# A change to a kernel

A Trainium2 kernel in Tile for eight cores. Each change is traced through the code before it is run; then its result is given, and at the end why.

## The inputs

From the reference program:

~~~python
kernel_name = 'mk_sandwich_d1_jaxref_r4_ddaa05'
_drawn_inputs = setup_float32
def setup_float32(seed: int=0):
    np.random.seed(seed)
    _w = jnp.asarray
    def _L0_attn_setup():
        import jax, jax.numpy as jnp
        import numpy as np
        import math
        D_MODEL = 512
        N_HEADS = 16
        D_HEAD = 128
        BATCH = 2
        SEQ = 512
        key = jax.random.key(0)
        ks = jax.random.split(key, 5)
        std = 0.02
        x = jax.random.normal(ks[0], (BATCH, SEQ, D_MODEL), dtype=jnp.float32)
        W_Q = std * jax.random.normal(ks[1], (N_HEADS, D_HEAD, D_MODEL), dtype=jnp.float32)
        W_K = std * jax.random.normal(ks[2], (N_HEADS, D_HEAD, D_MODEL), dtype=jnp.float32)
        W_V = std * jax.random.normal(ks[3], (N_HEADS, D_HEAD, D_MODEL), dtype=jnp.float32)
        W_O = std * jax.random.normal(ks[4], (N_HEADS, D_MODEL, D_HEAD), dtype=jnp.float32)
        return {'x': x, 'W_Q': W_Q, 'W_K': W_K, 'W_V': W_V, 'W_O': W_O}
    _L0_attn_in = _L0_attn_setup()
    def _L0_ffn_setup():
        import jax, jax.numpy as jnp
        import numpy as np
        D_MODEL = 512
        HIDDEN = int(2 * D_MODEL * 4 / 3)
        def ternary_quant(w):
            s = jnp.mean(jnp.abs(w))
            q = jnp.clip(jnp.round(w / s), -1.0, 1.0) * s
            return w + jax.lax.stop_gradient(q - w)
        key = jax.random.key(0)
        k0, k1, k2, k3 = jax.random.split(key, 4)
        x = jax.random.normal(k0, (4, 1024, D_MODEL), dtype=jnp.float32)
        std_in = 1.0 / np.sqrt(D_MODEL)
        std_h = 1.0 / np.sqrt(HIDDEN)
        w1 = jax.random.uniform(k1, (HIDDEN, D_MODEL), jnp.float32, -std_in, std_in)
        w3 = jax.random.uniform(k2, (HIDDEN, D_MODEL), jnp.float32, -std_in, std_in)
        w2 = jax.random.uniform(k3, (D_MODEL, HIDDEN), jnp.float32, -std_h, std_h)
        return {'x': x, 'w1': w1, 'w3': w3, 'w2': w2}
    _L0_ffn_in = _L0_ffn_setup()
    _d = {'L0_attn_x': _L0_attn_in['x'], 'L0_attn_W_Q': _L0_attn_in['W_Q'], 'L0_attn_W_K': _L0_attn_in['W_K'], 'L0_attn_W_V': _L0_attn_in['W_V'], 'L0_attn_W_O': _L0_attn_in['W_O'], 'L0_ffn_w1': _L0_ffn_in['w1'], 'L0_ffn_w3': _L0_ffn_in['w3'], 'L0_ffn_w2': _L0_ffn_in['w2']}
    _x0 = _d['L0_attn_x']
    _d['L0_attn_x'] = jax.random.normal(jax.random.fold_in(jax.random.key(0), 1), (2, 1024, 512), dtype=_x0.dtype)
    del _x0
    return _d
def setup_float32(seed=0):
    import zlib
    import numpy as np
    out = dict(_drawn_inputs(seed))
    spreads = {}
    factors = {}
    for name, (base, spread) in spreads.items():
        noise = np.random.default_rng([zlib.crc32(name.encode()), seed]).standard_normal(out[name].shape)
        drawn = base * np.exp(spread * noise) if base else spread * noise
        out[name] = jnp.asarray(drawn.astype(out[name].dtype))
    for name, factor in factors.items():
        out[name] = (out[name] * factor).astype(out[name].dtype)
    return out
def setup_inputs():
    return {k: jnp.asarray(v).astype(jnp.bfloat16) for k, v in setup_float32(0).items()}
~~~

## The kernel

This version passes the check below.

~~~python
import math
import ml_dtypes
import numpy as np
from concourse import bass, mybir
F32 = mybir.dt.float32
BF16 = mybir.dt.bfloat16
ALU = mybir.AluOpType
ACTF = mybir.ActivationFunctionType
AX = mybir.AxisListType
D = 512
S = 1024
HID = 1365
HPC = 4
GROUPS = [list(range(8))]
EPS = 1e-5
NCH = 11
CHUNKS = ((0, 512), (512, 256), (768, 256))
def input_shard_spec():
    heads = (("core_b", "hbm"), None, None)
    return {
        "L0_attn_W_Q": heads,
        "L0_attn_W_K": heads,
        "L0_attn_W_V": heads,
        "L0_attn_W_O": heads,
    }
def kernel(tc, ins, outs):
    nc = tc.nc
    out = outs[0]
    x_rows = ins["L0_attn_x"][:, :, :].flatten_outer_dims()
    wq, wk, wv, wo = (ins["L0_attn_W_" + n] for n in "QKVO")
    w1, w3, w2 = ins["L0_ffn_w1"], ins["L0_ffn_w3"], ins["L0_ffn_w2"]
    scale = 1.0 / math.sqrt(128)
    cst = np.zeros((128, 288), np.float32)
    cst[:, 0:128] = np.eye(128)
    for p in range(128):
        cst[p, 128 + (p // 64) * 16 + p % 16] = 1.0
    cst[:, 160:288] = np.triu(np.ones((128, 128)))
    ctable = nc.inline_tensor(cst.astype(ml_dtypes.bfloat16))
    mtab = np.ones((8, 48), np.float32)
    mtab[7, : 1360 - 1317] = 0.0
    mtable = nc.inline_tensor(mtab)
    with (
        tc.tile_pool(name="const", bufs=1) as cp,
        tc.tile_pool(name="work", bufs=2) as wp,
        tc.tile_pool(name="xnp", bufs=4) as xp,
        tc.tile_pool(name="small", bufs=8) as sp,
        tc.tile_pool(name="ps_s", bufs=3, space=bass.MemoryType.PSUM) as ps_s,
        tc.tile_pool(name="ps_z", bufs=2, space=bass.MemoryType.PSUM) as ps_z,
        tc.tile_pool(name="ps_m", bufs=3, space=bass.MemoryType.PSUM) as ps_m,
    ):
        cc_t = cp.tile([128, 288], BF16, name="cc_t")
        nc.sync.dma_start(out=cc_t[:], in_=ctable[:, :])
        ident = cc_t[:, 0:128]
        sel = cc_t[:, 128:160]
        tri = cc_t[:, 160:288]
        nat = {}
        def load_w(n, w, eng):
            tl = wp.tile([128, HPC, D], BF16, name="wnat")
            eng.dma_start(out=tl[:], in_=w[:, :, :].rearrange("h e d -> e h d"))
            nat[n] = tl
        load_w("q", wq, nc.sync)
        pid = nc.partition_id(engines=[mybir.EngineType.SP, mybir.EngineType.Activation])
        base = nc.snap((pid // 4) * 1024)
        xt2 = []
        for t2 in range(4):
            xx = cp.tile([128, 2, D], BF16, name=f"x{t2}")
            eng = nc.scalar if t2 % 2 == 0 else nc.sync
            eng.dma_start(out=xx[:], in_=x_rows[bass.ds(base + t2 * 256, 256), :].rearrange("(t p) d -> p t d", p=128))
            xt2.append(xx)
            if t2 == 1:
                load_w("k", wk, nc.sync)
        load_w("v", wv, nc.scalar)
        offA = nc.snap(pid * 176)
        offB = nc.s_assert_within(nc.snap(pid * 176 + 128 - (pid // 7) * 43), 0, HID - 48)
        nA = cp.tile([128, 2, D], BF16, name="nA")
        nB = cp.tile([48, 2, D], BF16, name="nB")
        for m, w in ((0, w1), (1, w3)):
            nc.sync.dma_start(out=nA[:, m], in_=w[bass.ds(offA, 128), :])
            nc.sync.dma_start(out=nB[:, m], in_=w[bass.ds(offB, 48), :])
        n2 = cp.tile([128, 4, 176], BF16, name="n2")
        with nc.allow_non_contiguous_dma("w2 column slices"):
            nc.sync.dma_start(out=n2[:, :, 0:128], in_=w2[:, bass.ds(offA, 128)].rearrange("(k p) r -> p k r", p=128))
            nc.sync.dma_start(out=n2[:, :, 128:176], in_=w2[:, bass.ds(offB, 48)].rearrange("(k p) r -> p k r", p=128))
            maskp = cp.tile([48, 1], F32, name="maskp")
            nc.sync.dma_start(out=maskp[:], in_=mtable[bass.ds(pid, 1), :].rearrange("o p -> p o"))
            maskf = cp.tile([128, 48], F32, name="maskf")
            nc.sync.dma_start(out=maskf[:], in_=mtable[bass.ds(pid, 1), :].to_broadcast([128, 48]))
        wonat = cp.tile([128, HPC, 4, 128], BF16, name="wonat")
        for h in range(HPC):
            nc.sync.dma_start(out=wonat[:, h], in_=wo[h, :, :].rearrange("(k p) e -> p k e", p=128))
        xo = []
        for c, (s0, w) in enumerate(CHUNKS):
            J = w // 128
            t_ = cp.tile([32 * J, D], BF16, name=f"xo{c}")
            for j in range(J):
                for b in range(2):
                    q = j * 32 + b * 16
                    nc.sync.dma_start(out=t_[q:q + 16, :],
                                      in_=x_rows[bass.ds(pid * 16 + (b * 1024 + s0 + j * 128), 16), :])
            xo.append(t_)
        ones32 = cp.tile([128, 128], F32, name="ones32")
        nc.vector.memset(ones32[:], 1.0)
        mhalf = cp.tile([128, 1], F32, name="mhalf")
        nc.vector.memset(mhalf[:], -0.5)
        eps_t = cp.tile([128, 1], F32, name="eps_t")
        nc.vector.memset(eps_t[:], EPS)
        def copy(i, o, a):
            if i % 2 == 0:
                nc.vector.tensor_copy(out=o, in_=a)
            else:
                nc.scalar.copy(out=o, in_=a)
        def stats(src, n=128):
            st = sp.tile([n, 6], F32, name="st")
            nc.vector.bn_stats(out=st[:], in_=src)
            mv = sp.tile([n, 2], F32, name="mv")
            nc.vector.bn_aggr(out=mv[:], in_=st[:])
            return mv
        def ln_stats(src, eps, n):
            mv = stats(src, n)
            rstd = sp.tile([n, 1], F32, name="rstd")
            nc.gpsimd.tensor_scalar(out=rstd[:], in0=mv[:, 1:2], scalar1=eps, scalar2=None, op0=ALU.add)
            nc.gpsimd.tensor_tensor(out=rstd[:], in0=rstd[:], in1=mhalf[0:n, :], op=ALU.pow)
            return mv, rstd
        xnT = cp.tile([128, 4, S], BF16, name="xnT")
        wT = {n: cp.tile([128, 4, D], BF16, name=f"w{n}T") for n in "qkv"}
        def weight_T(n):
            for k in range(4):
                pt = ps_m.tile([128, 4, 128], BF16, name="pm")
                for h in range(HPC):
                    nc.tensor.transpose(pt[:, h], nat[n][:, h, k * 128:(k + 1) * 128], ident)
                copy(k, wT[n][:, k, :], pt[:].rearrange("p h e -> p (h e)"))
        def x_pair(t2):
            xx = xt2[t2]
            mv = sp.tile([128, 2, 2], F32, name="mv2")
            for i in range(2):
                st = sp.tile([128, 6], F32, name="st")
                nc.vector.bn_stats(out=st[:], in_=xx[:, i])
                nc.vector.bn_aggr(out=mv[:, i], in_=st[:])
            rstd = sp.tile([128, 2], F32, name="rstd2")
            nc.gpsimd.tensor_scalar(out=rstd[:], in0=mv[:, :, 1], scalar1=EPS, scalar2=None, op0=ALU.add)
            nc.gpsimd.tensor_tensor(out=rstd[:], in0=rstd[:], in1=mhalf[:, 0:1].to_broadcast([128, 2]), op=ALU.pow)
            for i in range(2):
                t = t2 * 2 + i
                xn = xp.tile([128, D], BF16, name="xn")
                eng = nc.vector if i == 0 else nc.gpsimd
                eng.tensor_scalar(out=xn[:], in0=xx[:, i], scalar1=mv[:, i, 0:1], scalar2=rstd[:, i:i + 1],
                                  op0=ALU.subtract, op1=ALU.mult)
                pt = ps_m.tile([128, 4, 128], BF16, name="pm")
                for k in range(4):
                    nc.tensor.transpose(pt[:, k], xn[:, k * 128:(k + 1) * 128], ident)
                copy(1, xnT[:, :, t * 128:(t + 1) * 128], pt[:])
        qT = cp.tile([128, HPC, S], BF16, name="qT")
        kT = cp.tile([128, HPC, S], BF16, name="kT")
        v_sb = cp.tile([128, 8, HPC, 129], BF16, name="v_sb")
        nc.gpsimd.memset(v_sb[:, :, :, 128:129], 1.0)
        def project_qk(c, who):
            for h in range(HPC):
                for i, (n, dst) in enumerate((("q", qT), ("k", kT))):
                    p = ps_m.tile([128, 512], F32, name="pm")
                    for k in range(4):
                        nc.tensor.matmul(p[:], lhsT=wT[n][:, k, h * 128:(h + 1) * 128],
                                         rhs=xnT[:, k, c * 512:(c + 1) * 512], start=(k == 0), stop=(k == 3))
                    copy(i * who, dst[:, h, c * 512:(c + 1) * 512], p[:])
        def project_v(t, who):
            p = ps_m.tile([128, 4, 128], F32, name="pm")
            for k in range(4):
                nc.tensor.matmul(p[:].rearrange("p h e -> p (h e)"), lhsT=xnT[:, k, t * 128:(t + 1) * 128],
                                 rhs=wT["v"][:, k, :], start=(k == 0), stop=(k == 3))
            copy(who, v_sb[:, t, :, 0:128], p[:])
        woT = cp.tile([128, HPC, D], BF16, name="woT")
        def out_weight_T():
            for h in range(HPC):
                pt = ps_m.tile([128, 4, 128], BF16, name="pm")
                for k in range(4):
                    nc.tensor.transpose(pt[:, k], wonat[:, h, k], ident)
                copy(0, woT[:, h, :], pt[:].rearrange("p k d -> p (k d)"))
        zT = cp.tile([128, HPC, S], BF16, name="zT")
        lbuf = cp.tile([128, 8, HPC], F32, name="lbuf")
        def attend(c):
            s0, w = CHUNKS[c]
            J = w // 128
            mb = s0 // 128
            nm = mb + J
            segs, banks, off = {}, [], 0
            order = list(range(mb)) + [mb + j for j in range(J)]
            if J == 4:
                order = list(range(mb)) + [mb, mb + 1, mb + 3, mb + 2]
            cur, used = [], 0
            for m in order:
                st = max(0, (m - mb) * 128)
                width = w - st
                if used + width > 512:
                    banks.append((cur, off, used))
                    off, cur, used = off + used, [], 0
                cur.append((m, st, used, width))
                segs[m] = (off + used, st)
                used += width
            banks.append((cur, off, used))
            total = off + used
            zn = wp.tile([128, J, HPC, 128], BF16, name="zn")
            for h in range(HPC):
                pT = wp.tile([128, total], BF16, name="pT")
                for cur, off, used in banks:
                    sc = ps_s.tile([128, 512], F32, name="sc")
                    for m, st, o, width in cur:
                        nc.tensor.matmul(sc[:, o:o + width], lhsT=kT[:, h, m * 128:(m + 1) * 128],
                                         rhs=qT[:, h, s0 + st:s0 + w], start=True, stop=True)
                    nc.scalar.activation(out=pT[:, off:off + used], in_=sc[:, 0:used], func=ACTF.Exp, scale=scale)
                    for m, st, o, width in cur:
                        if m >= mb:
                            d = pT[:, off + o:off + o + 128]
                            nc.vector.tensor_tensor(out=d, in0=d, in1=tri, op=ALU.mult)
                for jp in range(J // 2):
                    z = ps_z.tile([128, 2, 129], F32, name="z")
                    for jj in range(2):
                        j = jp * 2 + jj
                        last = mb + j
                        for m in range(last + 1):
                            o, st = segs[m]
                            o += j * 128 - st
                            nc.tensor.matmul(z[:, jj], lhsT=pT[:, o:o + 128], rhs=v_sb[:, m, h, :],
                                             start=(m == 0), stop=(m == last))
                    rl = sp.tile([128, 2], F32, name="rl")
                    nc.vector.reciprocal(out=rl[:], in_=z[:, :, 128])
                    nc.vector.tensor_tensor(out=zn[:, jp * 2:jp * 2 + 2, h], in0=z[:, :, 0:128],
                                            in1=rl[:].unsqueeze(2).to_broadcast([128, 2, 128]), op=ALU.mult)
            for j in range(J):
                pt = ps_m.tile([128, 4, 128], BF16, name="pm")
                for h in range(HPC):
                    nc.tensor.transpose(pt[:, h], zn[:, j, h], ident)
                copy(j, zT[:, :, s0 + j * 128:s0 + (j + 1) * 128], pt[:])
        def exchange(c):
            s0, w = CHUNKS[c]
            J = w // 128
            send = cp.tile([128, J, D], BF16, name=f"send{c}")
            recv = recvs[c]
            for j in range(J):
                p = ps_m.tile([128, 512], F32, name="pm")
                for h in range(HPC):
                    nc.tensor.matmul(p[:], lhsT=zT[:, h, s0 + j * 128:s0 + (j + 1) * 128], rhs=woT[:, h, :],
                                     start=(h == 0), stop=(h == HPC - 1))
                copy(j, send[:, j], p[:])
            cc = hold["cc"]
            inc = cc.remote_dma_broadcast_einops(recv[:], send[:], remote_sem=cc.sems[2 + c],
                                                 rearrange="R (S a) j d -> S (R a) j d")
            cc.wait_inc(cc.sems[2 + c], inc, acquire=[recv[:]], expected_ns=2500)
            return recv
        fw = {}
        def ffn_weights():
            for m in range(2):
                nc.vector.tensor_scalar(out=nB[:, m], in0=nB[:, m], scalar1=maskp[:], scalar2=None, op0=ALU.mult)
            nc.vector.tensor_tensor(out=n2[:, :, 128:176], in0=n2[:, :, 128:176],
                                    in1=maskf[:].unsqueeze(1).to_broadcast([128, 4, 48]), op=ALU.mult)
            asum = cp.tile([128, 4], F32, name="asum")
            asumB = cp.tile([48, 2], F32, name="asumB")
            nc.vector.tensor_reduce(out=asum[:, 0:2], in_=nA[:], axis=AX.X, op=ALU.add, apply_absolute_value=True)
            nc.vector.tensor_reduce(out=asumB[:], in_=nB[:], axis=AX.X, op=ALU.add, apply_absolute_value=True)
            nc.vector.tensor_reduce(out=asum[:, 2:3], in_=n2[:], axis=AX.XY, op=ALU.add, apply_absolute_value=True)
            nc.vector.tensor_tensor(out=asum[0:48, 0:2], in0=asum[0:48, 0:2], in1=asumB[:], op=ALU.add)
            pm = ps_m.tile([1, 3], F32, name="pm")
            nc.tensor.matmul(pm[:], lhsT=ones32[:, 0:1], rhs=asum[:, 0:3], start=True, stop=True)
            tot_mine = cp.tile([1, 4], F32, name="tot_mine")
            nc.vector.memset(tot_mine[:], 0.0)
            nc.vector.tensor_copy(out=tot_mine[:, 0:3], in_=pm[:])
            cc = hold["cc"]
            inc = cc.remote_dma_broadcast_einops(tot_all[:], tot_mine[:], remote_sem=cc.sems[0], repeat="R p c -> S p R c")
            cc.wait_inc(cc.sems[0], inc, acquire=[tot_all[:]], expected_ns=2000)
            tot = cp.tile([1, 4], F32, name="tot")
            nc.vector.tensor_reduce(out=tot[:], in_=tot_all[:].rearrange("p r c -> p c r"), axis=AX.X, op=ALU.add)
            pm2 = ps_m.tile([128, 4], F32, name="pm")
            nc.tensor.matmul(pm2[:], lhsT=ones32[0:1, :], rhs=tot[:], start=True, stop=True)
            s_all = cp.tile([128, 3], F32, name="s_all")
            nc.vector.tensor_scalar(out=s_all[:], in0=pm2[:, 0:3], scalar1=1.0 / (HID * D), scalar2=None, op0=ALU.mult)
            inv_s = cp.tile([128, 3], F32, name="inv_s")
            nc.vector.reciprocal(out=inv_s[:], in_=s_all[:])
            half_s1 = cp.tile([128, 1], F32, name="half_s1")
            nc.vector.tensor_scalar(out=half_s1[:], in0=s_all[:, 0:1], scalar1=0.5, scalar2=None, op0=ALU.mult)
            epsf = cp.tile([128, 1], F32, name="epsf")
            nc.vector.tensor_tensor(out=epsf[:], in0=inv_s[:, 0:1], in1=inv_s[:, 1:2], op=ALU.mult)
            nc.vector.tensor_tensor(out=epsf[:], in0=epsf[:], in1=inv_s[:, 2:3], op=ALU.mult)
            nc.vector.tensor_tensor(out=epsf[:], in0=epsf[:], in1=epsf[:], op=ALU.mult)
            nc.vector.tensor_scalar(out=epsf[:], in0=epsf[:], scalar1=4.0 * EPS, scalar2=None, op0=ALU.mult)
            def ternarize(ap, sc):
                nc.vector.tensor_scalar(out=ap, in0=ap, scalar1=sc, scalar2=192.0, op0=ALU.mult, op1=ALU.add)
                nc.vector.tensor_scalar(out=ap, in0=ap, scalar1=191.0, scalar2=193.0, op0=ALU.max, op1=ALU.min)
                nc.vector.tensor_scalar(out=ap, in0=ap, scalar1=192.0, scalar2=None, op0=ALU.subtract)
            for m in range(2):
                ternarize(nA[:, m], inv_s[:, m:m + 1])
                ternarize(nB[:, m], inv_s[0:48, m:m + 1])
            ternarize(n2[:], inv_s[:, 2:3])
            w13m = cp.tile([128, 2 * 4 * 176], BF16, name="w13m")
            for m in range(2):
                pt = ps_m.tile([128, 704], BF16, name="pm")
                for k in range(4):
                    nc.tensor.transpose(pt[:, k * 128:(k + 1) * 128], nA[:, m, k * 128:(k + 1) * 128], ident)
                    nc.tensor.transpose(pt[:, 512 + k * 48:560 + k * 48], nB[:, m, k * 128:(k + 1) * 128], ident[0:48, 0:48])
                copy(0, w13m[:, m * 512:(m + 1) * 512], pt[:, 0:512])
                copy(1, w13m[:, 1024 + m * 192:1024 + (m + 1) * 192], pt[:, 512:704])
            w2mA = cp.tile([128, D], BF16, name="w2mA")
            w2mB = cp.tile([48, D], BF16, name="w2mB")
            pt = ps_m.tile([128, 4, 128], BF16, name="pm")
            for k in range(4):
                nc.tensor.transpose(pt[:, k], n2[:, k, 0:128], ident)
            nc.vector.tensor_copy(out=w2mA[:], in_=pt[:].rearrange("p k d -> p (k d)"))
            pt = ps_m.tile([48, 4, 128], BF16, name="pm")
            for k in range(4):
                nc.tensor.transpose(pt[:, k], n2[:, k, 128:176], ident)
            nc.vector.tensor_copy(out=w2mB[:], in_=pt[:].rearrange("p k d -> p (k d)"))
            inc = cc.remote_dma_broadcast_einops(w13[:], w13m[:], remote_sem=cc.sems[1], repeat="R p f -> S p R f")
            inc += cc.remote_dma_broadcast_einops(w2a[:], w2mA[:], remote_sem=cc.sems[1],
                                                  repeat="R p d -> S p R d")
            inc += cc.remote_dma_broadcast_einops(w2b[:], w2mB[:], remote_sem=cc.sems[1],
                                                  repeat="R (i j) d -> S (R j) i d", sizes={"i": 3})
            cc.wait_inc(cc.sems[1], inc, acquire=[w13[:], w2a[:], w2b[:]], expected_ns=13000)
            w13B = cp.tile([128, 8, 3, 8, 16], BF16, name="w13B")
            for i in range(3):
                nc.vector.tensor_copy(
                    out=w13B[:, :, i],
                    in_=w13[:, :, 1024:1408].rearrange("p r (m i j) -> p m i r j", m=8, i=3)[:, :, i],
                )
            def w13_chunk(i, m, k):
                if i < 8:
                    o = m * 512 + k * 128
                    return w13[:, i, o:o + 128]
                return w13B[:, m * 4 + k, i - 8].rearrange("p r j -> p (r j)")
            fw.update(chunk=w13_chunk, w2a=w2a, w2b=w2b, half_s1=half_s1, epsf=epsf)
        def ffn(c, recv):
            s0, w = CHUNKS[c]
            J = w // 128
            T = 32 * J
            acc = ps_m.tile([T, 512], F32, name="pm")
            for j in range(J):
                nc.tensor.matmul(acc[j * 32:(j + 1) * 32, :], lhsT=sel, rhs=recv[:, j, :], start=True, stop=True)
            mv, rstd = ln_stats(acc[:], EPS, T)
            x1 = wp.tile([T, D], F32, name="x1")
            nc.vector.tensor_scalar(out=x1[:], in0=acc[:], scalar1=mv[:, 0:1], scalar2=rstd[:],
                                    op0=ALU.subtract, op1=ALU.mult)
            nc.vector.tensor_tensor(out=x1[:], in0=x1[:], in1=xo[c][:], op=ALU.add)
            mv, rstd = ln_stats(x1[:], EPS, T)
            xn2 = wp.tile([T, D], BF16, name="xn2")
            nc.vector.tensor_scalar(out=xn2[:], in0=x1[:], scalar1=mv[:, 0:1], scalar2=rstd[:],
                                    op0=ALU.subtract, op1=ALU.mult)
            pt = ps_m.tile([128, 4, T], BF16, name="pm")
            for k in range(4):
                nc.tensor.transpose(pt[:, k], xn2[:, k * 128:(k + 1) * 128], ident[0:T, 0:T])
            xn2T = wp.tile([128, 4, T], BF16, name="xn2T")
            nc.scalar.copy(out=xn2T[:], in_=pt[:])
            g = wp.tile([128, NCH, T], BF16, name="g")
            G = 512 // T
            for i0 in range(0, NCH, G):
                n = min(G, NCH - i0)
                h1 = ps_m.tile([128, G, T], F32, name="pm")
                h3 = ps_m.tile([128, G, T], F32, name="pm")
                for m, hp in ((0, h1), (1, h3)):
                    for i in range(n):
                        for k in range(4):
                            nc.tensor.matmul(hp[:, i], lhsT=fw["chunk"](i0 + i, m, k),
                                             rhs=xn2T[:, k, :], start=(k == 0), stop=(k == 3))
                th_t = wp.tile([128, 512], F32, name="th")
                th = th_t[:].rearrange("p (g t) -> p g t", t=T)
                nc.scalar.activation(out=th[:, 0:n], in_=h1[:, 0:n], func=ACTF.Tanh, scale=fw["half_s1"][:])
                nc.vector.scalar_tensor_tensor(out=th[:, 0:n], in0=th[:, 0:n], scalar=1.0, in1=h1[:, 0:n],
                                               op0=ALU.add, op1=ALU.mult)
                nc.vector.tensor_tensor(out=g[:, i0:i0 + n], in0=th[:, 0:n], in1=h3[:, 0:n], op=ALU.mult)
            y = ps_m.tile([T, 512], F32, name="pm")
            for i in range(NCH):
                rhs = fw["w2a"][:, i, :] if i < 8 else fw["w2b"][:, i - 8, :]
                nc.tensor.matmul(y[:], lhsT=g[:, i], rhs=rhs, start=(i == 0), stop=(i == NCH - 1))
            mv, rstd = ln_stats(y[:], fw["epsf"][0:T, :], T)
            th_t = wp.tile([128, 512], F32, name="th")
            y2 = th_t[0:T, :]
            nc.vector.tensor_scalar(out=y2, in0=y[:], scalar1=mv[:, 0:1], scalar2=rstd[:],
                                    op0=ALU.subtract, op1=ALU.mult)
            fin = cp.tile([T, D], BF16, name=f"fin{c}")
            nc.vector.tensor_tensor(out=fin[:], in0=y2, in1=x1[:], op=ALU.add)
            every = everys[c]
            cc = hold["cc"]
            inc = cc.remote_dma_broadcast_einops(every, fin[:], remote_sem=cc.sems[5 + c], repeat="R p f -> S p R f")
            cc.wait_inc(cc.sems[5 + c], inc, acquire=[every], expected_ns=3500)
            for j in range(J):
                for b in range(2):
                    o = s0 + j * 128
                    q = j * 32 + b * 16
                    eng = nc.sync if (j + b) % 2 == 0 else nc.scalar
                    eng.dma_start(out=out[b, o:o + 128, :].rearrange("(r a) d -> a r d", r=8),
                                  in_=every[q:q + 16, :, :])
        hold = {}
        def program():
            weight_T("q")
            x_pair(0)
            x_pair(1)
            weight_T("k")
            project_qk(0, 1)
            x_pair(2)
            x_pair(3)
            weight_T("v")
            for t in range(4):
                project_v(t, t)
            ffn_weights()
            attend(0)
            project_qk(1, 0)
            for t in range(4, 8):
                project_v(t, 0)
            out_weight_T()
            r = [None] * len(CHUNKS)
            r[0] = exchange(0)
            for c in range(1, len(CHUNKS)):
                attend(c)
                r[c] = exchange(c)
            for c in range(len(CHUNKS)):
                ffn(c, r[c])
        recvs = [cp.tile([128, w // 128, D], BF16, name=f"recv{c}") for c, (s0, w) in enumerate(CHUNKS)]
        every0 = cp.tile([128, 8, D], BF16, name="every0")
        every1 = cp.tile([128, 8, D], BF16, name="every1")
        everys = [every0[:], every1[0:64], every1[64:128]]
        tot_all = cp.tile([1, 8, 4], F32, name="tot_all")
        w13 = cp.tile([128, 8, 1408], BF16, name="w13")
        w2a = cp.tile([128, 8, D], BF16, name="w2a")
        w2b = cp.tile([128, 3, D], BF16, name="w2b")
        shared = [t[:] for t in recvs + [every0, every1, tot_all, w13, w2a, w2b]]
        with tc.collective(replica_groups=GROUPS, shared_outs=shared, sems=8) as cc:
            hold["cc"] = cc
            program()
~~~

## The check

Each version is built for the chip and then run in the instruction-level simulator with its race detector on. The run must end, and the outputs must be finite and agree with the reference within bounds. A version can fail by a data race, a semaphore race, a deadlock, NaN or inf, wrong values, a read of memory that it has not written, or a refusal by the build. The simulator fills memory that was never written with NaN and refuses most reads of bytes that still belong to an earlier tile. Tile gives a tile its slot at its first write; tiles of one tag take their slots in the order in which the code first writes them, while other ready work may be reordered; a deadlock over slots is found when the kernel is built. The race detector takes semaphore waits and drains, with what follows from them, as order. Queue order serves between TensorE's matmuls and transposes, except in the row-tile case below; on another engine it does not order a compute instruction's write after an earlier compute instruction's read, whatever the distance. It also counts as data races, when nothing orders them, two engines on one PSUM bank and 32-partition quadrant, reads included; two matmuls from different row tiles of one tiling mode into one bank and quadrant; and two Pool instructions in which different Q7 cores both read or both write the same 16 partitions, the cores being counted from each operand's start partition. A wait on an engine's compute instruction covers its earlier compute instructions. Most reads of SBUF or PSUM bytes last written under another tensor's name are refused, padding included.

## Change 1, to the kernel above

~~~diff
--- before.py
+++ after.py
@@ -42,9 +42,11 @@
     with (
         tc.tile_pool(name="const", bufs=1) as cp,
         tc.tile_pool(name="work", bufs=2) as wp,
+        tc.tile_pool(name="natp", bufs=3) as npl,
         tc.tile_pool(name="xnp", bufs=4) as xp,
         tc.tile_pool(name="small", bufs=8) as sp,
-        tc.tile_pool(name="ps_s", bufs=3, space=bass.MemoryType.PSUM) as ps_s,
+        tc.tile_pool(name="ps_s", bufs=2, space=bass.MemoryType.PSUM) as ps_s,
+        tc.tile_pool(name="ps_f", bufs=1, space=bass.MemoryType.PSUM) as ps_f,
         tc.tile_pool(name="ps_z", bufs=2, space=bass.MemoryType.PSUM) as ps_z,
         tc.tile_pool(name="ps_m", bufs=3, space=bass.MemoryType.PSUM) as ps_m,
     ):
@@ -55,21 +57,22 @@
         tri = cc_t[:, 160:288]
         nat = {}
         def load_w(n, w, eng):
-            tl = wp.tile([128, HPC, D], BF16, name="wnat")
+            tl = npl.tile([128, HPC, D], BF16, name="nat")
             eng.dma_start(out=tl[:], in_=w[:, :, :].rearrange("h e d -> e h d"))
             nat[n] = tl
         load_w("q", wq, nc.sync)
         pid = nc.partition_id(engines=[mybir.EngineType.SP, mybir.EngineType.Activation])
         base = nc.snap((pid // 4) * 1024)
-        xt2 = []
-        for t2 in range(4):
-            xx = cp.tile([128, 2, D], BF16, name=f"x{t2}")
-            eng = nc.scalar if t2 % 2 == 0 else nc.sync
-            eng.dma_start(out=xx[:], in_=x_rows[bass.ds(base + t2 * 256, 256), :].rearrange("(t p) d -> p t d", p=128))
-            xt2.append(xx)
-            if t2 == 1:
-                load_w("k", wk, nc.sync)
-        load_w("v", wv, nc.scalar)
+        xt2 = [cp.tile([128, 2, D], BF16, name=f"x{t2}") for t2 in range(4)]
+        def load_x(t2, eng):
+            eng.dma_start(out=xt2[t2][:],
+                          in_=x_rows[bass.ds(base + t2 * 256, 256), :].rearrange("(t p) d -> p t d", p=128))
+        load_x(0, nc.scalar)
+        load_x(1, nc.scalar)
+        load_w("k", wk, nc.sync)
+        load_x(2, nc.sync)
+        load_x(3, nc.sync)
+        load_w("v", wv, nc.sync)
         offA = nc.snap(pid * 176)
         offB = nc.s_assert_within(nc.snap(pid * 176 + 128 - (pid // 7) * 43), 0, HID - 48)
         nA = cp.tile([128, 2, D], BF16, name="nA")
@@ -85,9 +88,10 @@
             nc.sync.dma_start(out=maskp[:], in_=mtable[bass.ds(pid, 1), :].rearrange("o p -> p o"))
             maskf = cp.tile([128, 48], F32, name="maskf")
             nc.sync.dma_start(out=maskf[:], in_=mtable[bass.ds(pid, 1), :].to_broadcast([128, 48]))
-        wonat = cp.tile([128, HPC, 4, 128], BF16, name="wonat")
+        wonat = npl.tile([128, HPC, D], BF16, name="nat")
         for h in range(HPC):
-            nc.sync.dma_start(out=wonat[:, h], in_=wo[h, :, :].rearrange("(k p) e -> p k e", p=128))
+            nc.sync.dma_start(out=wonat[:, h].rearrange("p (k e) -> p k e", k=4),
+                              in_=wo[h, :, :].rearrange("(k p) e -> p k e", p=128))
         xo = []
         for c, (s0, w) in enumerate(CHUNKS):
             J = w // 128
@@ -123,12 +127,12 @@
             return mv, rstd
         xnT = cp.tile([128, 4, S], BF16, name="xnT")
         wT = {n: cp.tile([128, 4, D], BF16, name=f"w{n}T") for n in "qkv"}
-        def weight_T(n):
+        def weight_T(n, who):
             for k in range(4):
                 pt = ps_m.tile([128, 4, 128], BF16, name="pm")
                 for h in range(HPC):
                     nc.tensor.transpose(pt[:, h], nat[n][:, h, k * 128:(k + 1) * 128], ident)
-                copy(k, wT[n][:, k, :], pt[:].rearrange("p h e -> p (h e)"))
+                copy(who, wT[n][:, k, :], pt[:].rearrange("p h e -> p (h e)"))
         def x_pair(t2):
             xx = xt2[t2]
             mv = sp.tile([128, 2, 2], F32, name="mv2")
@@ -142,9 +146,8 @@
             for i in range(2):
                 t = t2 * 2 + i
                 xn = xp.tile([128, D], BF16, name="xn")
-                eng = nc.vector if i == 0 else nc.gpsimd
-                eng.tensor_scalar(out=xn[:], in0=xx[:, i], scalar1=mv[:, i, 0:1], scalar2=rstd[:, i:i + 1],
-                                  op0=ALU.subtract, op1=ALU.mult)
+                nc.vector.tensor_scalar(out=xn[:], in0=xx[:, i], scalar1=mv[:, i, 0:1], scalar2=rstd[:, i:i + 1],
+                                        op0=ALU.subtract, op1=ALU.mult)
                 pt = ps_m.tile([128, 4, 128], BF16, name="pm")
                 for k in range(4):
                     nc.tensor.transpose(pt[:, k], xn[:, k * 128:(k + 1) * 128], ident)
@@ -153,14 +156,16 @@
         kT = cp.tile([128, HPC, S], BF16, name="kT")
         v_sb = cp.tile([128, 8, HPC, 129], BF16, name="v_sb")
         nc.gpsimd.memset(v_sb[:, :, :, 128:129], 1.0)
-        def project_qk(c, who):
-            for h in range(HPC):
+        def project_qk(s0, w, who):
+            G = 512 // w
+            for h in range(0, HPC, G):
                 for i, (n, dst) in enumerate((("q", qT), ("k", kT))):
-                    p = ps_m.tile([128, 512], F32, name="pm")
-                    for k in range(4):
-                        nc.tensor.matmul(p[:], lhsT=wT[n][:, k, h * 128:(h + 1) * 128],
-                                         rhs=xnT[:, k, c * 512:(c + 1) * 512], start=(k == 0), stop=(k == 3))
-                    copy(i * who, dst[:, h, c * 512:(c + 1) * 512], p[:])
+                    p = ps_m.tile([128, G, w], F32, name="pm")
+                    for g in range(G):
+                        for k in range(4):
+                            nc.tensor.matmul(p[:, g], lhsT=wT[n][:, k, (h + g) * 128:(h + g + 1) * 128],
+                                             rhs=xnT[:, k, s0:s0 + w], start=(k == 0), stop=(k == 3))
+                    copy(i * who, dst[:, h:h + G, s0:s0 + w], p[:])
         def project_v(t, who):
             p = ps_m.tile([128, 4, 128], F32, name="pm")
             for k in range(4):
@@ -172,7 +177,7 @@
             for h in range(HPC):
                 pt = ps_m.tile([128, 4, 128], BF16, name="pm")
                 for k in range(4):
-                    nc.tensor.transpose(pt[:, k], wonat[:, h, k], ident)
+                    nc.tensor.transpose(pt[:, k], wonat[:, h, k * 128:(k + 1) * 128], ident)
                 copy(0, woT[:, h, :], pt[:].rearrange("p k d -> p (k d)"))
         zT = cp.tile([128, HPC, S], BF16, name="zT")
         lbuf = cp.tile([128, 8, HPC], F32, name="lbuf")
@@ -232,7 +237,7 @@
         def exchange(c):
             s0, w = CHUNKS[c]
             J = w // 128
-            send = cp.tile([128, J, D], BF16, name=f"send{c}")
+            send = npl.tile([128, J, D], BF16, name="nat") if J == 4 else cp.tile([128, J, D], BF16, name=f"send{c}")
             recv = recvs[c]
             for j in range(J):
                 p = ps_m.tile([128, 512], F32, name="pm")
@@ -247,20 +252,22 @@
             return recv
         fw = {}
         def ffn_weights():
-            for m in range(2):
-                nc.vector.tensor_scalar(out=nB[:, m], in0=nB[:, m], scalar1=maskp[:], scalar2=None, op0=ALU.mult)
             nc.vector.tensor_tensor(out=n2[:, :, 128:176], in0=n2[:, :, 128:176],
                                     in1=maskf[:].unsqueeze(1).to_broadcast([128, 4, 48]), op=ALU.mult)
             asum = cp.tile([128, 4], F32, name="asum")
             asumB = cp.tile([48, 2], F32, name="asumB")
-            nc.vector.tensor_reduce(out=asum[:, 0:2], in_=nA[:], axis=AX.X, op=ALU.add, apply_absolute_value=True)
-            nc.vector.tensor_reduce(out=asumB[:], in_=nB[:], axis=AX.X, op=ALU.add, apply_absolute_value=True)
-            nc.vector.tensor_reduce(out=asum[:, 2:3], in_=n2[:], axis=AX.XY, op=ALU.add, apply_absolute_value=True)
+            junk = wp.tile([128, 704], BF16, name="junk")
+            for m in range(2):
+                nc.scalar.activation(out=junk[:, 0:512], in_=nA[:, m], func=ACTF.Abs, accum_out=asum[:, m:m + 1])
+                nc.scalar.activation(out=junk[0:48, 0:512], in_=nB[:, m], func=ACTF.Abs, scale=maskp[:],
+                                     accum_out=asumB[:, m:m + 1])
+            nc.scalar.activation(out=junk[:], in_=n2[:].rearrange("p k r -> p (k r)"), func=ACTF.Abs,
+                                 accum_out=asum[:, 2:3])
             nc.vector.tensor_tensor(out=asum[0:48, 0:2], in0=asum[0:48, 0:2], in1=asumB[:], op=ALU.add)
             pm = ps_m.tile([1, 3], F32, name="pm")
             nc.tensor.matmul(pm[:], lhsT=ones32[:, 0:1], rhs=asum[:, 0:3], start=True, stop=True)
             tot_mine = cp.tile([1, 4], F32, name="tot_mine")
-            nc.vector.memset(tot_mine[:], 0.0)
+            nc.gpsimd.memset(tot_mine[:], 0.0)
             nc.vector.tensor_copy(out=tot_mine[:, 0:3], in_=pm[:])
             cc = hold["cc"]
             inc = cc.remote_dma_broadcast_einops(tot_all[:], tot_mine[:], remote_sem=cc.sems[0], repeat="R p c -> S p R c")
@@ -280,32 +287,35 @@
             nc.vector.tensor_tensor(out=epsf[:], in0=epsf[:], in1=inv_s[:, 2:3], op=ALU.mult)
             nc.vector.tensor_tensor(out=epsf[:], in0=epsf[:], in1=epsf[:], op=ALU.mult)
             nc.vector.tensor_scalar(out=epsf[:], in0=epsf[:], scalar1=4.0 * EPS, scalar2=None, op0=ALU.mult)
+            inv_sB = cp.tile([48, 2], F32, name="inv_sB")
+            nc.vector.tensor_scalar(out=inv_sB[:], in0=inv_s[0:48, 0:2], scalar1=maskp[:], scalar2=None, op0=ALU.mult)
             def ternarize(ap, sc):
                 nc.vector.tensor_scalar(out=ap, in0=ap, scalar1=sc, scalar2=192.0, op0=ALU.mult, op1=ALU.add)
                 nc.vector.tensor_scalar(out=ap, in0=ap, scalar1=191.0, scalar2=193.0, op0=ALU.max, op1=ALU.min)
-                nc.vector.tensor_scalar(out=ap, in0=ap, scalar1=192.0, scalar2=None, op0=ALU.subtract)
             for m in range(2):
                 ternarize(nA[:, m], inv_s[:, m:m + 1])
-                ternarize(nB[:, m], inv_s[0:48, m:m + 1])
+                ternarize(nB[:, m], inv_sB[:, m:m + 1])
             ternarize(n2[:], inv_s[:, 2:3])
+            def unbias(out, in_):
+                nc.vector.tensor_scalar(out=out, in0=in_, scalar1=192.0, scalar2=None, op0=ALU.subtract)
             w13m = cp.tile([128, 2 * 4 * 176], BF16, name="w13m")
             for m in range(2):
                 pt = ps_m.tile([128, 704], BF16, name="pm")
                 for k in range(4):
                     nc.tensor.transpose(pt[:, k * 128:(k + 1) * 128], nA[:, m, k * 128:(k + 1) * 128], ident)
                     nc.tensor.transpose(pt[:, 512 + k * 48:560 + k * 48], nB[:, m, k * 128:(k + 1) * 128], ident[0:48, 0:48])
-                copy(0, w13m[:, m * 512:(m + 1) * 512], pt[:, 0:512])
-                copy(1, w13m[:, 1024 + m * 192:1024 + (m + 1) * 192], pt[:, 512:704])
+                unbias(w13m[:, m * 512:(m + 1) * 512], pt[:, 0:512])
+                unbias(w13m[:, 1024 + m * 192:1024 + (m + 1) * 192], pt[:, 512:704])
             w2mA = cp.tile([128, D], BF16, name="w2mA")
             w2mB = cp.tile([48, D], BF16, name="w2mB")
             pt = ps_m.tile([128, 4, 128], BF16, name="pm")
             for k in range(4):
                 nc.tensor.transpose(pt[:, k], n2[:, k, 0:128], ident)
-            nc.vector.tensor_copy(out=w2mA[:], in_=pt[:].rearrange("p k d -> p (k d)"))
+            unbias(w2mA[:], pt[:].rearrange("p k d -> p (k d)"))
             pt = ps_m.tile([48, 4, 128], BF16, name="pm")
             for k in range(4):
                 nc.tensor.transpose(pt[:, k], n2[:, k, 128:176], ident)
-            nc.vector.tensor_copy(out=w2mB[:], in_=pt[:].rearrange("p k d -> p (k d)"))
+            unbias(w2mB[:], pt[:].rearrange("p k d -> p (k d)"))
             inc = cc.remote_dma_broadcast_einops(w13[:], w13m[:], remote_sem=cc.sems[1], repeat="R p f -> S p R f")
             inc += cc.remote_dma_broadcast_einops(w2a[:], w2mA[:], remote_sem=cc.sems[1],
                                                   repeat="R p d -> S p R d")
@@ -324,15 +334,15 @@
                     return w13[:, i, o:o + 128]
                 return w13B[:, m * 4 + k, i - 8].rearrange("p r j -> p (r j)")
             fw.update(chunk=w13_chunk, w2a=w2a, w2b=w2b, half_s1=half_s1, epsf=epsf)
-        def ffn(c, recv):
+        def ffn_pre(c, recv):
             s0, w = CHUNKS[c]
             J = w // 128
             T = 32 * J
-            acc = ps_m.tile([T, 512], F32, name="pm")
+            acc = ps_f.tile([T, 512], F32, name="pf")
             for j in range(J):
                 nc.tensor.matmul(acc[j * 32:(j + 1) * 32, :], lhsT=sel, rhs=recv[:, j, :], start=True, stop=True)
             mv, rstd = ln_stats(acc[:], EPS, T)
-            x1 = wp.tile([T, D], F32, name="x1")
+            x1 = cp.tile([T, D], F32, name=f"x1_{c}")
             nc.vector.tensor_scalar(out=x1[:], in0=acc[:], scalar1=mv[:, 0:1], scalar2=rstd[:],
                                     op0=ALU.subtract, op1=ALU.mult)
             nc.vector.tensor_tensor(out=x1[:], in0=x1[:], in1=xo[c][:], op=ALU.add)
@@ -340,16 +350,21 @@
             xn2 = wp.tile([T, D], BF16, name="xn2")
             nc.vector.tensor_scalar(out=xn2[:], in0=x1[:], scalar1=mv[:, 0:1], scalar2=rstd[:],
                                     op0=ALU.subtract, op1=ALU.mult)
-            pt = ps_m.tile([128, 4, T], BF16, name="pm")
+            pt = ps_f.tile([128, 4, T], BF16, name="pf")
             for k in range(4):
                 nc.tensor.transpose(pt[:, k], xn2[:, k * 128:(k + 1) * 128], ident[0:T, 0:T])
             xn2T = wp.tile([128, 4, T], BF16, name="xn2T")
             nc.scalar.copy(out=xn2T[:], in_=pt[:])
+            return x1, xn2T
+        def ffn_main(c, x1, xn2T):
+            s0, w = CHUNKS[c]
+            J = w // 128
+            T = 32 * J
             g = wp.tile([128, NCH, T], BF16, name="g")
             G = 512 // T
             for i0 in range(0, NCH, G):
                 n = min(G, NCH - i0)
-                h1 = ps_m.tile([128, G, T], F32, name="pm")
+                h1 = ps_s.tile([128, G, T], F32, name="sc")
                 h3 = ps_m.tile([128, G, T], F32, name="pm")
                 for m, hp in ((0, h1), (1, h3)):
                     for i in range(n):
@@ -362,7 +377,7 @@
                 nc.vector.scalar_tensor_tensor(out=th[:, 0:n], in0=th[:, 0:n], scalar=1.0, in1=h1[:, 0:n],
                                                op0=ALU.add, op1=ALU.mult)
                 nc.vector.tensor_tensor(out=g[:, i0:i0 + n], in0=th[:, 0:n], in1=h3[:, 0:n], op=ALU.mult)
-            y = ps_m.tile([T, 512], F32, name="pm")
+            y = ps_f.tile([T, 512], F32, name="pf")
             for i in range(NCH):
                 rhs = fw["w2a"][:, i, :] if i < 8 else fw["w2b"][:, i - 8, :]
                 nc.tensor.matmul(y[:], lhsT=g[:, i], rhs=rhs, start=(i == 0), stop=(i == NCH - 1))
@@ -386,29 +401,35 @@
                                   in_=every[q:q + 16, :, :])
         hold = {}
         def program():
-            weight_T("q")
+            weight_T("q", 1)
             x_pair(0)
+            project_qk(0, 256, 1)
             x_pair(1)
-            weight_T("k")
-            project_qk(0, 1)
+            weight_T("k", 1)
+            project_qk(256, 256, 1)
+            weight_T("v", 0)
+            for t in range(4):
+                project_v(t, t)
             x_pair(2)
             x_pair(3)
-            weight_T("v")
-            for t in range(4):
-                project_v(t, t)
             ffn_weights()
             attend(0)
-            project_qk(1, 0)
+            project_qk(512, 512, 0)
             for t in range(4, 8):
                 project_v(t, 0)
             out_weight_T()
-            r = [None] * len(CHUNKS)
+            r, f = [None] * 3, [None] * 3
             r[0] = exchange(0)
-            for c in range(1, len(CHUNKS)):
-                attend(c)
-                r[c] = exchange(c)
-            for c in range(len(CHUNKS)):
-                ffn(c, r[c])
+            attend(1)
+            f[0] = ffn_pre(0, r[0])
+            r[1] = exchange(1)
+            attend(2)
+            r[2] = exchange(2)
+            ffn_main(0, *f[0])
+            f[1] = ffn_pre(1, r[1])
+            f[2] = ffn_pre(2, r[2])
+            ffn_main(1, *f[1])
+            ffn_main(2, *f[2])
         recvs = [cp.tile([128, w // 128, D], BF16, name=f"recv{c}") for c, (s0, w) in enumerate(CHUNKS)]
         every0 = cp.tile([128, 8, D], BF16, name="every0")
         every1 = cp.tile([128, 8, D], BF16, name="every1")
~~~

### Trace

**Step 1. Hunks in order.**
- Pools: new `natp` (3 slots); `ps_s` goes from 3 to 2; new `ps_f` (1).
- Loads: `nat` tag; `xt2` is filled by `load_x` on other queues.
- `wonat` moves to tag `nat`, shape `[128, HPC, D]`.
- `weight_T(n, who)`: one engine copies all four pieces.
- `x_pair`: both `xn` are made on VectorE.
- `project_qk(s0, w, who)`: G heads per PSUM tile.
- `out_weight_T`: new slice of `wonat`.
- `exchange`: `send` of chunk 0 takes tag `nat`.
- `ffn_weights`: ScalarE Abs sums with `junk`, Pool memset of `tot_mine`, `inv_sB`, and `unbias` on PSUM evacuation.
- `ffn` is split into `ffn_pre` and `ffn_main`; tags `pf` and `sc`; `x1_{c}` in `const`.
- `program()` is reordered.

**Step 2. Space.** PSUM: 2 + 1 + 2 + 3 = 8 banks, of 8.
SBUF per partition, in bytes. Const:
- `cc_t` 576, x 8192, `nA` 2048, `nB` 2048, `n2` 1408, `xo` 3072, `ones32` 512.
- `xnT` 8192, `wT` 12288, `qT` and `kT` 16384, `v_sb` 8256, `woT` 4096, `zT` 8192.
- Two sends 4096, `w13m` 2816, `w2mA` and `w2mB` 2048, `w13B` 6144, recvs 8192, everys 16384.
- `w13` 22528, `w2a` 8192, `w2b` 3072, `fin` 3072, `x1` 6144.
- Sum 157952. Small tiles padded to 32 bytes add 832.

Work: zn 4096 + pT 3840 (1920 columns, chunk 2) + junk 1408 + xn2 1024 + xn2T 1024 + g 2816 + th 2048 = 16256, twice 32512. `natp` 12288, `xnp` 4096, `small` 6·8·32 = 1536.
Total 157952 + 832 + 32512 + 12288 + 4096 + 1536 = 209216. The Trainium skill's SBUF page gives about 208 KiB usable, so it fits by about 3600.

**Step 3. Does the `nat` rotation cycle?** First writes run q, k, v, `wonat`, `send0`. `wonat` needs q's slot, released by the 16 transposes of `weight_T("q", 1)`. For data those need only the q load and `cc_t`, both ahead of `wonat` on the sync queue. The `xo`, mask and `n2` loads do not feed them. `send0` needs k's slot, whose readers are the transposes of `weight_T("k", 1)`, ahead in program order. No cycle.

**Step 4. Does `wonat` keep its layout?** The write views `wonat[:, h]` as `p (k e)` with k=4; the read takes `wonat[:, h, k * 128:(k + 1) * 128]`. For h=0, k=2 both name columns 256..383. They agree.

**Step 5. Do two groups in one bank of `project_qk` harm each other?** With w=256, G=2, the tile is `[128, 2, 256]` fp32, 2 KiB. The loop finishes k=0..3 for g=0 before g=1 issues its `start`. That `start` clears written bits over the bank, by the Trainium skill's PSUM page, but not data, and g=0 adds nothing later. The copy's shapes match: `dst[:, h:h + 2, s0:s0 + 256]`. With w=512, G=1. The arithmetic is sound.

**Step 6. Who writes the operands of the first `project_qk`?** The new order is:

`weight_T("q", 1)`, `x_pair(0)`, `project_qk(0, 256, 1)`, `x_pair(1)`, `weight_T("k", 1)`.

First trip: h=0, i=0, n="q". `lhsT=wT["q"][:, 0, 0:128]` was written by `copy(who, wT[n][:, k, :], ...)` in `weight_T("q", 1)`. `rhs=xnT[:, 0, 0:256]` was written by `x_pair(0)`, t=0 and t=1. Both are good.

Second trip: h=0, i=1, n="k". `lhsT=wT["k"][:, 0, 0:128]`. The only writer of `wT["k"]` is `weight_T("k", 1)`, two calls later. The tile is a fresh `cp.tile([128, 4, D], BF16, name="wkT")` with no memset. The same holds for k=1..3, and for heads 2 and 3 at h=2. The pair loop `(("q", qT), ("k", kT))` always does both, with no argument to skip k.

Could the scheduler move the later write ahead? Dependencies follow the traced order. A matmul traced before the write has no producer, and the write becomes a write after a read. The matmul therefore consumes bytes nobody has written.

In the old program `weight_T("k")` preceded `project_qk(0, 1)`, so this is new.

**Step 7. Does a later call mend `kT` 0..255?** The next calls are `project_qk(256, 256, 1)` and `project_qk(512, 512, 0)`. Columns 0..255 of `kT` are never recomputed, and `attend(0)` reads them for m=0 and m=1. The bad read would reach every output even if it were tolerated: memory never written is NaN, so the matmul would carry NaN.

How it surfaces turns on the tool. The tile also has no slot at the read, since a slot comes at the first write. The printed lines do not show how the builder treats that; in either case the cause is an unwritten tile.

**Step 8. Remaining places: `x_pair`, `project_v`, `weight_T("v", 0)`.** `project_v(t, t)` for t=0..3 reads `xnT` columns 0..511, filled by pairs 0 and 1, and `wT["v"]`, written just before. `project_qk(256, 256, 1)` reads columns 256..511 after `x_pair(1)`. These have their writers first.

**Step 9. `ffn_weights`.** Masked `nB`: Abs with `scale=maskp[:]` gives 0 for masked rows, and `inv_sB` 0 makes their ternarized value 192, which `unbias` turns into 0. Values 191, 192 and 193 are exact in bf16, whose step there is 1, so the transposes carry them unchanged. `asum` columns 0..2 are written by `accum_out` before the matmul reads `asum[:, 0:3]`; column 3 is unread. `unbias` takes one PSUM input and writes SBUF, legal for VectorE. The `tot_mine` memset goes to SBUF on Pool, which is legal too.

**Step 10. `ps_f` with one slot.** Order is acc0, pt0, y0, acc1, pt1, acc2, pt2, y1, y2. pt0 needs `xn2`, whose chain has finished reading acc0. y0 is written in `ffn_main(0)` after pt0 is copied out. y1 follows pt2. `xn2T` has two slots: the third, for chunk 2, needs chunk 0's released by `ffn_main(0)`, which comes earlier. No cycle.

**Step 11. Weighing.** The one fault found is certain on every schedule: `project_qk(0, 256, 1)` reads `wT["k"]` before anything writes it. It is met near the start, ahead of any collective. The forecast is a failure as a read of unwritten memory. Less likely labels for the same cause are NaN detected downstream or a refusal or stall while building.

Verdict before the run: it reads memory that it has not written, or goes out of bounds (chance of passing: 3 in 100).

### Result

The version read memory that it had not written, or went out of bounds.

~~~text
concourse.bass_interp.WorkerFailure: Worker process crashed during simulation: 1 (exit code 1), 2 (exit code 1), 3 (exit code 1), 4 (exit code 1), 5 (exit code 1), 6 (exit code 1), 7 (exit code 1), 8 (exit code 1)
Worker 1 raised RuntimeError: Attempt to read data for sbuf tensor wkT_232 (id: 28) accessed memory that's uninitialized
(The other workers' errors are in this exception's `raised`, and on stderr.)
~~~

## Trying a fix

Step 6 found this fault. The message's `wkT_232` is the tile named `wkT`, that is `wT["k"]`: `project_qk(0, 256, 1)` reads it before `weight_T("k", 1)`, its only writer. All eight workers crash. The writer must precede that first call; the other projections already follow their writers.

~~~diff
--- before.py
+++ after.py
@@ -404,7 +404,7 @@
             weight_T("q", 1)
             x_pair(0)
+            weight_T("k", 1)
             project_qk(0, 256, 1)
             x_pair(1)
-            weight_T("k", 1)
             project_qk(256, 256, 1)
             weight_T("v", 0)
~~~

All four pieces of `wkT` are now written before any matmul reads them, and the split projection stays. No tile is added, so SBUF and the 8 PSUM banks are unchanged, and the failing version already got through the build. The key load precedes `wonat` on the sync queue, so no slot cycle appears. What remains is code the crash hid: the `accum_out` sums, `unbias`, the reused `nat` slot and the split feed-forward. Their arithmetic and order appear sound. Chance of passing: 88 in 100.

The patched version passed the check.

The run confirms the order fix: the patched version passes the whole check, though it was not run on a chip. The patch cures the fault. It keeps the split projection and its place before `x_pair(1)`. It gives up the chance to project the queries of columns 0 to 255 ahead of the key transposes. Moving the projection below `weight_T("k", 1)` would also give the read its writer. No run tested the other hunks alone.

## Why change 1 failed

The deciding rule is that a matmul's read of unwritten memory fails. It comes from the stated check and the message; the order comes from the code. In the first kernel `weight_T("k")` stood before `project_qk(0, 1)`, which protected the same loop.

A chip would be harmed too (not run): `kT` columns 0 to 255 would be projected from whatever bytes SBUF held, and no later call rewrites them, while every `attend` reads them.

The trace in hindsight. Step 6 decided it, by running the second trip of the pair loop instead of stopping at the query operand. The space sum of step 2 recounts to 209216 bytes, about 3600 below the limit of about 208 KiB, and chunk 2's `pT` to 1920 columns.

Step 1 is loose on the loads: of the four `x` tiles only `x1` and `x2` change queue, and the load of `wv` moves to the sync queue as well. Nothing in the fault turns on it. The result settles the doubt left in step 7, how the tool treats a read before the tile's first write. The build accepted it and the simulator refused the read, so neither NaN downstream nor a build refusal came first. Steps 3 and 10, on the slots of `nat` and `pf`, closed without a fault, and the patched version keeps those lines and passes.

To carry over. When a call is moved earlier in a program of helper functions, run its inner loops and list each tile that they read. Find the call that writes each tile, and check that it still comes first, including operands that the moved call's arguments do not name.
